# A change to a kernel

A Trainium2 kernel in raw Bass. Each change is traced through the code before it is run; then its result is given, and at the end why.

## The kernel

This version passes the check below. Parts that the changes do not touch are left out, as marked.

~~~python
from contextlib import ExitStack
import concourse.bass as bass
from concourse import mybir
F32 = mybir.dt.float32
BF16 = mybir.dt.bfloat16
F16 = mybir.dt.float16
I32 = mybir.dt.int32
U32 = mybir.dt.uint32
ALU = mybir.AluOpType
ACT = mybir.ActivationFunctionType
AX = mybir.AxisListType
P = 128
MASKED = -1.0e30
EPS = 1e-5
DROP = 4096
def decoder_layer(nc, x, ctx_in, w_qk, w_v, slope, wk, w_xv, bv, wq, bq, wo, bo,
                  gate_w, gate_b, expert_bias, w1, b1, w2, b2, out):
    B, S, D = x.shape
    SK = ctx_in.shape[1]
    E, _, F = w1.shape
    DC = D // P
    KC = 3
    SP_ = SK // KC
    FC = F // P
    N = B * S
    TILES = -(-N // P)
    SLOTS = TILES + E - 1
    COLS = SLOTS + 2
    WE = 2 * DC * F
    QW = WE // 4
    QF = F // 4
    SCALE = float(D) ** -0.5
    assert S <= P and SP_ * KC == SK and SP_ <= P and DC == 2 and FC * D == DC * F
    with ExitStack() as stack:
        def sb(name, shape, dt=F32):
            return stack.enter_context(nc.sbuf_tensor(name, shape, dt))
        def sem(name):
            return stack.enter_context(nc.semaphore(name))
        x2_rows = nc.dram_tensor("x2_rows", [N, D], F32, kind="Internal").ap()
        b2_parts = nc.dram_tensor("b2_parts", [3, E, D], BF16, kind="Internal").ap()
        w_hi = sb("w_hi", [P, E * WE], F16)
        w_lo = sb("w_lo", [P, E * WE], BF16)
        b2_rows = sb("b2_rows", [P, E * D], BF16)
# ... lines 44 to 46 left out
        ones3 = sb("ones3", [P, P], BF16)
# ... lines 48 to 82 left out
        work = sb("work", [P, 5888])
        class Room:
            def __init__(self):
                self.at = 0
            def take(self, rows, *shape, dt=F32):
                n = 1
                for d in shape:
                    n *= d
                words = n if dt == F32 else n // 2
                v = work[0:rows, self.at:self.at + words]
                self.at += words
                assert self.at <= work.shape[1]
                if dt != F32:
                    v = v.bitcast(dt)
                if len(shape) == 2:
                    v = v.rearrange("p (a b) -> p a b", b=shape[1])
                if len(shape) == 3:
                    v = v.rearrange("p (a b c) -> p a b c", b=shape[1], c=shape[2])
                return v
        own = sb("cw_own", [SP_, KC, D])
        room = Room()
# ... lines 104 to 121 left out
        row_out = sb("row_out", [P, COLS], I32)
        slot_expert = sb("slot_expert", [1, COLS], I32)
        slots_used = sb("slots_used", [1, 2], I32)
        idx_in = [sb(f"idx_in{u}", [P, 1], I32) for u in range(2)]
        idx_out = [sb(f"idx_out{u}", [P, 1], I32) for u in range(2)]
        room = Room()
        place16 = room.take(S, B, P, dt=F16)
        slot16 = room.take(S, B, 2, COLS, dt=F16)
        hid = room.take(P, F)
        hid_hi = room.take(P, FC, P, dt=F16)
        hid_lo = room.take(P, FC, P, dt=BF16)
        xg = [room.take(P, D) for u in range(2)]
        xgT_hi = room.take(P, DC, P, dt=F16)
        xgT_lo = room.take(P, DC, P, dt=BF16)
        y3 = room.take(P, D)
        y3n_both = room.take(P, 2 * D)
        y3n = [y3n_both[:, 0:D], y3n_both[:, D:2 * D]]
        x_keep = room.take(P, D)
        bank = [stack.enter_context(nc.psum_tensor(f"bank{n}", [P, 512], F32)) for n in range(8)]
        def cols2(b, n=S):
            return bank[b][:, 0:DC * n].rearrange("p (c n) -> p c n", c=DC)
        names = """x0_in x_in xw_ready ctx_in0 ctx_in1 wqk_in wv_in
            slope_in a_in m_in gate_in b1_in b2_raw_in ident_ready ones_ready
            alibi_flat alibi_ready wide_ready tables_ready
# ... lines 146 to 161 left out
        gathered = [s["gathered0"], s["gathered1"]]
        scattered = [s["scattered0"], s["scattered1"]]
        idx_ready = [s["idx_ready0"], s["idx_ready1"]]
        oidx_ready = [s["oidx_ready0"], s["oidx_ready1"]]
        def waited(e):
            e.sem_inc(s["passed"], 1)
        class Step:
            def __init__(self, t, u):
                self.t, self.u = t, u
                self.n = 2 * t + u
                self.a, self.b, self.c, self.d, self.g = (self.batch(k) for k in range(5))
            def batch(self, k):
                n = self.n - k
                return n if not isinstance(n, int) or 0 <= n < B else None
            def half(self, k):
                side = (self.u - k) % 2
                return side, self.t + (self.u - k - side) // 2
        STAGES = 5
        FIRST = 4
        assert FIRST + E == B + STAGES - 1
        def part(w, e, q):
            return w[:, bass.ds(e * WE + q * QW, QW)]
        def staged(q):
            return stage[:, q * QW:(q + 1) * QW]
        def has_expert(p):
            return not isinstance(p.n, int) or p.n >= FIRST
        FULL = -(-(STAGES - 1) // 2)
        def run_steps(e, step, between=None):
            for n in range(2 * FULL):
                if between:
                    between(n)
                step(Step(n // 2, n % 2))
            with e.Fori(FULL, B // 2) as t:
                for u in range(2):
                    step(Step(t, u))
            for n in range(B, B + STAGES - 1):
                step(Step(n // 2, n % 2))
        block = stack.enter_context(nc.Block())
        @block.sync
        def _(sp):
            def load_ctx(k, step):
                side, before = step.half(k)
                if not (isinstance(before, int) and before == 0):
                    sp.wait_ge(s["ccT_psum"], step.n - k - 1)
                sp.dma_start(cw[side].rearrange("p c d -> p (c d)") if side else cw[side][:, :, :].rearrange("p c d -> p (c d)"),
                             ctx_in[bass.ds(step.n - k, 1), :, :].rearrange("o (p c) d -> (o p) (c d)", c=KC)).then_inc(c_in[side], 16)
            def load_expert(e):
                if isinstance(e, int) and e == 0:
                    sp.wait_ge(s["bx_psum"], 1)
                    sp.wait_ge(s["m_psum"], 1)
                for q in (3, 0, 2, 1):
                    if not (isinstance(e, int) and e == 0):
                        sp.wait_ge(s[f"lo_ready{q}"], e)
                        sp.wait_ge(s[f"hi_ready{q}"], e)
                        waited(sp)
                    if q < 2:
                        src = w1[bass.ds(e, 1), q * P:(q + 1) * P, :].rearrange("o p f -> p (o f)")
                        sp.dma_start(stage[:, q * QW:(q + 1) * QW], src).then_inc(s[f"stage_in{q}"], 16)
                    else:
                        h = q - 2
                        src = w2[bass.ds(e, 1), h * F // 2:(h + 1) * F // 2, :].rearrange("o (c p) d -> p (o c) d", p=P)
                        sp.dma_start(stage[:, q * QW:(q + 1) * QW].rearrange("p (c d) -> p c d", d=D), src).then_inc(s[f"stage_in{q}"], 16)
            def load(name, dst, src):
                sp.dma_start(dst, src, allow_slow_non_contiguous=True).then_inc(s[name], 16)
            def load_weight(name, dst, src):
                load(name, dst, src.rearrange("(c p) e -> p c e", p=P))
            def step(p):
                if p.g is not None:
                    sp.wait_ge(s["x2_ready"], p.g + 1)
                    sp.dma_start(x2_rows[bass.ds(p.g * S, S), :], x2[:, :]).then_inc(s["x2_stored"], 16)
                if p.batch(1) is not None and not (isinstance(p.n, int) and p.n < 3):
                    load_ctx(1, p)
                if not (isinstance(p.n, int) and p.n in (FIRST - 1 + E, *range(FIRST - 1))):
                    load_expert(p.n - FIRST + 1)
            sp.sem_inc(s["x2_stored"], 16)
            load("x0_in", x_all[:, 0, :], x[0])
            load_weight("wqk_in", wqk_s[:, :, :], w_qk)
            load("slope_in", slope_c[:, :], slope.partition_broadcast(S))
            load("x_in", x_all[:, 1:B, :], x[1:B].rearrange("b s d -> s b d"))
            load_weight("wv_in", raw_wv, w_v)
            load_weight("a_in", raw_wq, wq)
            load_weight("a_in", raw_wk, wk)
            load("a_in", bq_col[:, :], bq.rearrange("(c p) -> p c", p=P))
            load_ctx(0, Step(0, 0))
            load_weight("m_in", raw_wo, wo)
            load_weight("m_in", raw_xv, w_xv)
            load("m_in", bv_col[:, :], bv.rearrange("(c p) -> p c", p=P))
            load("m_in", bo_row[:, :], bo.rearrange("(o d) -> o d", o=1))
            load_ctx(0, Step(0, 1))
            load("gate_in", gw_raw[:, :], gate_w)
            load("gate_in", gb_raw[:, 0, :], gate_b.partition_broadcast(S))
            load("gate_in", gb_raw[:, 1, :], expert_bias.partition_broadcast(S))
            load("b1_in", b1_raw[:, :], b1.rearrange("e (c p) -> (e c) p", p=P))
            load("b2_raw_in", b2_raw[:, :], b2)
            run_steps(sp, step)
        @block.gpsimd
        def _(pool):
# ... lines 259 to 262 left out
            def rstd(n, k, rows):
                var = st[0:rows, 8 * n + 2:8 * n + 3]
                pool.wait_ge(s[f"y{n}_agg"], k + 1)
                pool.tensor_tensor(var, var, st[0:rows, 40:41], ALU.add).then_inc(s[f"y{n}_eps"], 1)
                pool.wait_ge(s[f"y{n}_eps"], k + 1)
                pool.tensor_tensor(var, var, st[0:rows, 41:42], ALU.pow).then_inc(s[f"y{n}_rstd"], 1)
            def split_lo(p, q):
                e = p.n - FIRST
                pool.wait_ge(s[f"hi_ready{q}"], e + 1)
                pool.wait_ge(s[f"stage_in{q}"], 16 * (e + 1))
                pool.tensor_tensor(part(w_lo, e, q), staged(q), part(w_hi, e, q), ALU.subtract).then_inc(s[f"lo_ready{q}"], 1)
# ... lines 274 to 285 left out
            pool.memset(ones[:, :], 1.0).then_inc(s["ones_ready"], 1)
            pool.memset(ones3[:, :], 0.0).then_inc(s["ident_ready"], 1)
            pool.memset(ones16[:, :], 1.0).then_inc(s["ones_ready"], 1)
            pool.wait_ge(s["ident_ready"], 3)
            pool.memset(ones3[0:3, :], 1.0).then_inc(s["ones_ready"], 1)
            pool.wait_ge(s["ones_ready"], 8)
            pool.affine_select(out=low16[:, :], in_=ones16[:, :], compare_op=ALU.is_gt, fill=0.0, base=0,
# ... lines 293 to 296 left out
            def copy_x(p):
# ... lines 298 to 302 left out
                pool.tensor_tensor(xw[side][:, :], x_all[:, bass.ds(p.a, 1), :].rearrange("p o d -> p (o d)"),
                                   ones[0:S, 0:1].to_broadcast([S, D]), ALU.mult).then_inc(s["xw_ready"], 1)
            def step(p):
                if p.a is not None:
# ... lines 307 to 310 left out
                    rstd(2, p.g, S)
                if p.c is not None:
                    add_bias(p)
                if has_expert(p):
                    split_lo(p, 0)
                    split_lo(p, 1)
            def between(n):
                if n == 1:
                    pool.memset(b2_rows[:, :].bitcast(F32), 0.0).then_inc(s["b2_zeroed"], 1)
                if n == 3:
                    pool.wait_ge(s["b2_split"], 1)
                    pool.dma_start(b2_parts.rearrange("n e d -> e n d"), b2_split[:, :, :]).then_inc(s["b2_stored"], 16)
            run_steps(pool, step, between)
            pool.wait_ge(s["b2_stored"], 16)
            pool.wait_ge(s["b2_zeroed"], 1)
            pool.dma_start(b2_rows[0:3, :], b2_parts.rearrange("n e d -> n (e d)")).then_inc(s["b2_in"], 16)
            last_row = pool.to_reg(N - 1)
            def gather(u, k):
                pool.wait_ge(idx_ready[u], k + 1)
                waited(pool)
                pool.indirect_dma_start(xg[u], None, x2_rows, bass.IndirectOffsetOnAxis(ap=idx_in[u][:, :].bitcast(U32), axis=0),
                                        bounds_check=last_row, oob_is_err=False).then_inc(gathered[u], 16)
            def keep(u, k):
                pool.wait_ge(gathered[u], 16 * (k + 1))
                pool.wait_ge(s["y3_ready"], 2 * k + u + 1)
                waited(pool)
                pool.tensor_scalar(x_keep, xg[u], 1.0, 0.0, ALU.mult, ALU.add).then_inc(s["kept"], 1)
                pool.wait_ge(s["kept"], 2 * k + u + 1)
                pool.wait_ge(s["xgT_psum"], 2 * k + u + 1)
            pool.wait_ge(s["x2_stored"], 16 * (B + 1))
            gather(0, 0)
            gather(1, 0)
            pool.wait_ge(s["used_ready"], 2)
            used = pool.value_load(slots_used[0:1, 0:1], min_val=TILES, max_val=SLOTS)
            with pool.Fori(0, SLOTS // 2) as t:
                for u in range(2):
                    with pool.If(2 * t + u < used):
                        keep(u, t)
                        gather(u, t + 1)
                        rstd(3, 2 * t + u, P)
                        pool.wait_ge(s["o_ready"], 2 * t + u + 1)
                        pool.wait_ge(oidx_ready[u], t + 1)
                        waited(pool)
                        pool.indirect_dma_start(out.rearrange("b s d -> (b s) d"),
                                                bass.IndirectOffsetOnAxis(ap=idx_out[u][:, :].bitcast(U32), axis=0),
                                                y3n[u], None, bounds_check=last_row, oob_is_err=False).then_inc(scattered[u], 16)
            for u in range(2):
                slots = (used + 1 - u) // 2
                pool.wait_ge(scattered[u], 16 * slots)
                pool.wait_ge(gathered[u], 16 * (slots + 1))
        @block.scalar
        def _(act):
            def copy(dst, src, scale=1.0):
                return act.activation(dst, src, ACT.Copy, scale=scale)
            def split_hi(p, q):
                e = p.n - FIRST
                act.wait_ge(s[f"stage_in{q}"], 16 * (e + 1))
                copy(part(w_hi, e, q), staged(q)).then_inc(s[f"hi_ready{q}"], 1)
            def step(p):
                if p.b is not None:
                    act.wait_ge(s["pT_psum"], p.b + 1)
                    copy(pT[:, :], bank[1][0:S, 0:S]).then_inc(s["pT_ready"], 1)
                if p.d is not None:
                    act.wait_ge(s["pcT_psum"], p.d + 1)
                    copy(pcT[:, :, :], bank[2][0:SP_, 0:KC * S].rearrange("p (c n) -> p c n", c=KC)).then_inc(s["pcT_ready"], 1)
                if p.b is not None:
                    act.wait_ge(s["uT_psum"], p.b + 1)
                    copy(uT[:, :, :], cols2(4)).then_inc(s["uT_ready"], 1)
                if p.a is not None:
                    act.wait_ge(s["xT_psum"], p.a + 1)
                    copy(xT[:, :, :], cols2(0)).then_inc(s["xT_ready"], 1)
                if has_expert(p):
                    split_hi(p, 2)
                if p.d is not None:
                    act.wait_ge(s["ccT_psum"], p.d + 1)
                    copy(ccT[:, :, :], cols2(1)).then_inc(s["ccT_ready"], 1)
                if p.c is not None:
                    act.wait_ge(s["x1T_psum"], p.c + 1)
                    copy(x1T[:, :, :], cols2(3)).then_inc(s["x1T_ready"], 1)
                if p.a is not None:
                    act.wait_ge(s["gT_psum"], p.a + 1)
                    copy(gT[:, :, :], cols2(0), SCALE).then_inc(s["gT_ready"], 1)
                if p.g is not None:
                    act.wait_ge(s["x2T_psum"], p.g + 1)
                    copy(x2T[:, :, :], cols2(7)).then_inc(s["x2T_ready"], 1)
                if p.c is not None:
                    act.wait_ge(s["cT_psum"], p.c + 1)
                    copy(cT[:, 0, :], bank[5][:, 0:SK]).then_inc(s["cT_ready"], 1)
                    act.wait_ge(s["rT_psum"], p.c + 1)
                    act.wait_ge(s["c_ready"], 1)
                    for d in range(DC):
                        act.activation(rT[:, d, :], cols2(2)[:, d, :], ACT.Identity, bias=c_x[:, d:d + 1]).then_inc(s["rT_ready"], 1)
                if p.a is not None:
                    act.wait_ge(s["sc_max"], p.a + 1)
                    act.activation(pr[:, :], sc[:, :], ACT.Exp, bias=st[0:S, 0:1], accum_out=st[0:S, 1:2]).then_inc(s["p_ready"], 1)
                if has_expert(p):
                    split_hi(p, 1)
                if p.c is not None:
                    act.wait_ge(s["sc2_max"], p.c + 1)
                    act.activation(pc[:, :], bank[5][0:S, 0:SK], ACT.Exp, bias=st[0:S, 2:3], accum_out=st[0:S, 3:4]).then_inc(s["pc_ready"], 1)
            def between(n):
                if n == 1:
                    act.wait_ge(s["wvT_psum"], 1)
                    copy(wvT[:, :, :], bank[4][:, :].rearrange("p (c d) -> p c d", c=DC)).then_inc(s["wvT_ready"], 1)
                if n == 2:
                    act.wait_ge(s["a_psum"], 1)
                    copy(a_x[:, :, :], bank[6][:, :].rearrange("p (c d) -> p c d", c=DC), SCALE).then_inc(s["a_ready"], 1)
                    act.wait_ge(s["c_psum"], 1)
                    copy(c_x[:, :], bank[5][:, 0:DC], SCALE).then_inc(s["c_ready"], 1)
                    act.wait_ge(s["woT_psum"], 1)
                    copy(woT, bank[7][:, :].rearrange("p (c d) -> p c d", c=DC)).then_inc(s["woT_ready"], 1)
                if n == 3:
                    act.wait_ge(s["m_psum"], 1)
                    copy(m_x[:, :, :], bank[6][:, :].rearrange("p (c d) -> p c d", c=DC)).then_inc(s["m_ready"], 1)
                    act.wait_ge(s["gwT_psum"], 1)
                    copy(gwT[:, :, :], bank[2][:, 0:DC * E].rearrange("p (c d) -> p c d", c=DC)).then_inc(s["gwT_ready"], 1)
                    act.wait_ge(s["bx_psum"], 1)
                    copy(b_x[:, :], bank[7][0:S, 0:D]).then_inc(s["bx_ready"], 1)
                    copy(b1T[:, :], bank[2][:, DC * E:DC * E + E * FC]).then_inc(s["b1_ready"], 1)
            run_steps(act, step, between)
            def xg_evacuated(n):
                act.wait_ge(s["xgT_psum"], n + 1)
                copy(xgT_hi, cols2(6, P)).then_inc(s["xgT_hi_ready"], 1)
            xg_evacuated(0)
            act.wait_ge(s["b1_ready"], 1)
            act.wait_ge(s["used_ready"], 2)
            used = act.value_load(slots_used[0:1, 0:1], min_val=TILES, max_val=SLOTS)
            with act.Fori(0, SLOTS // 2) as t:
                for u in range(2):
                    n = 2 * t + u
                    with act.If(n < used):
                        e = act.value_load(slot_expert[0:1, bass.ds(n, 1)], min_val=0, max_val=E - 1)
                        for q in range(4):
                            act.wait_ge(s[f"h{q}_psum"], n + 1)
                            for k in range(FC // 4):
                                c = q * FC // 4 + k
                                last = act.activation(hid[:, c * P:(c + 1) * P], bank[q][:, k * P:(k + 1) * P], ACT.Relu,
                                                      bias=b1T[:, bass.ds(e * FC + c, 1)])
                            last.then_inc(s[f"h{q}_ready"], 1)
                        xg_evacuated(n + 1)
        @block.vector
        def _(dve):
            done = [0]
            def link(ins):
                done[0] += 1
                ins.then_inc(s["route"], 1)
                dve.wait_ge(s["route"], done[0])
            dve.wait_ge(s["ones_ready"], 9)
            dve.wait_ge(s["slope_in"], 16)
            dve.tensor_copy(num[:, :], iota_i[0:S, P:2 * P])
            dve.tensor_copy(num16[:, :], iota_i[0:S, P:2 * P])
            link(dve.tensor_copy(sc[:, :], iota_i[0:S, 0:S]))
            dve.tensor_scalar(alibi[:, :], sc[:, :], slope_c[:, 0:1], None, ALU.mult).then_inc(s["alibi_flat"], 1)
            def ln_mean(n, y, rows, k):
                part = st[0:rows, 38 + 6 * n:44 + 6 * n]
                dve.wait_ge(s[f"y{n}_ready"], k + 1 + (n == 3))
                dve.bn_stats(part, y).then_inc(s[f"y{n}_bn"], 1)
            def ln_merge(n, rows, k):
                part = st[0:rows, 38 + 6 * n:44 + 6 * n]
                dve.wait_ge(s[f"y{n}_bn"], k + 1)
                waited(dve)
                dve.bn_aggr(st[0:rows, 8 * n + 1:8 * n + 3], part).then_inc(s[f"y{n}_agg"], 1)
            def ln_apply(n, dst, y, rows, k):
                dve.wait_ge(s[f"y{n}_rstd"], k + 1)
                return dve.tensor_scalar(dst, y, st[0:rows, 8 * n + 1:8 * n + 2], st[0:rows, 8 * n + 2:8 * n + 3],
                                         ALU.subtract, ALU.mult)
            def split_hi(p, q):
                e = p.n - FIRST
                dve.wait_ge(s[f"stage_in{q}"], 16 * (e + 1))
                dve.tensor_copy(part(w_hi, e, q), staged(q)).then_inc(s[f"hi_ready{q}"], 1)
            def split_lo(p, q):
                e = p.n - FIRST
                dve.wait_ge(s[f"hi_ready{q}"], e + 1)
                dve.wait_ge(s[f"stage_in{q}"], 16 * (e + 1))
                dve.tensor_tensor(part(w_lo, e, q), staged(q), part(w_hi, e, q), ALU.subtract).then_inc(s[f"lo_ready{q}"], 1)
            def step(p):
                if p.b is not None:
# ... lines 488 to 492 left out
                if p.c is not None:
                    if not (isinstance(p.c, int) and p.c == 0):
                        dve.wait_ge(s["x1b_ready"], p.c)
                    ln_apply(1, x1[:, :], y1[:, :], S, p.c).then_inc(s["x1_ready"], 1)
                if p.g is not None:
                    dve.wait_ge(s["x2_stored"], 16 * p.g + 16)
                    ln_apply(2, x2[:, :], y2[:, :], S, p.g).then_inc(s["x2_ready"], 1)
                if has_expert(p):
                    split_hi(p, 0)
# ... lines 502 to 522 left out
                if p.b is not None:
# ... lines 524 to 527 left out
                    dve.scalar_tensor_tensor(y1[:, :], bank[4][0:S, 0:D], st[0:S, 4:5],
                                             x_all[:, bass.ds(p.b, 1), :].rearrange("p o d -> p (o d)"),
                                             ALU.mult, ALU.add).then_inc(s["y1_ready"], 1)
                    ln_mean(1, y1[:, :], S, p.b)
                if p.d is not None:
# ... lines 533 to 535 left out
                    dve.scalar_tensor_tensor(y2[:, :], bank[6][0:S, 0:D], st[0:S, 5:6], x1b[p.half(3)[0]][:, :],
                                             ALU.mult, ALU.add).then_inc(s["y2_ready"], 1)
                if p.b is not None:
                    ln_merge(1, S, p.b)
# ... lines 540 to 543 left out
            def between(n):
                if n == 1:
                    dve.wait_ge(s["m_in"], 16 * 4)
                    dve.tensor_copy(bv_wide[:, :, :], bv_col[:, :].unsqueeze(2).to_broadcast([P, DC, S])).then_inc(s["wide_ready"], 1)
                    dve.wait_ge(s["gate_in"], 16 * 3)
                    dve.tensor_tensor(gb[:, :], gb_raw[:, 0, :], gb_raw[:, 1, :], ALU.add).then_inc(s["logit_ready"], 1)
                if n != 2:
                    return
                dve.wait_ge(s["b2_raw_in"], 16)
                hi, mid, low = (b2_split[:, n, :] for n in range(3))
                link(dve.tensor_copy(hi, b2_raw[:, :]))
                link(dve.tensor_tensor(b2_raw[:, :], b2_raw[:, :], hi, ALU.subtract))
                link(dve.tensor_copy(mid, b2_raw[:, :]))
                link(dve.tensor_tensor(b2_raw[:, :], b2_raw[:, :], mid, ALU.subtract))
                dve.tensor_copy(low, b2_raw[:, :]).then_inc(s["b2_split"], 1)
            run_steps(dve, step, between)
            scratch = Room()
            scratch.at = 4800
            def room(*shape):
                return scratch.take(S, *shape)
            order = [0]
            def do(ins, *after):
                order[0] += 1
                ins.then_inc(s["route2"], 1)
                return order[0]
            def need(n):
                dve.wait_ge(s["route2"], n)
            def rows(v, n):
                return v.unsqueeze(1).to_broadcast([S, n, v.shape[-1]])
            def cols(v, n):
                return v.unsqueeze(2).to_broadcast([S, v.shape[-1], n])
# ... lines 575 to 633 left out
            need(do(dve.tensor_tensor(slot16[:, :, 1, :], rows(num[:, 0:COLS], B), cols(slot, COLS), ALU.is_equal)))
            dve.tensor_tensor(slot16[:, :, 0, :], slot16[:, :, 1, :], cols(token, COLS), ALU.mult).then_inc(s["table16_ready"], 1)
            starts = room(COLS, E - 1)
            owner = room(COLS)
# ... lines 638 to 644 left out
            need(a)
            dve.tensor_copy(slot_expert[:, :], owner[0:1, :]).then_inc(s["used_ready"], 1)
            dve.wait_ge(s["table_psum"], 1)
            for u in range(2):
                dve.tensor_copy(idx_in[u][:, :], bank[5][:, u:u + 1]).then_inc(idx_ready[u], 1)
            unused = y3[:, 0:COLS]
            need(do(dve.tensor_scalar(unused, bank[5][:, COLS:2 * COLS], -float(DROP), float(DROP), ALU.mult, ALU.add)))
            do(dve.tensor_copy(row_in[:, :], bank[5][:, 0:COLS]))
            need(do(dve.tensor_tensor(row_out[:, :], bank[5][:, 0:COLS], unused, ALU.add)))
            dve.sem_inc(s["y3_ready"], 1)
            def flat(v):
                return v.rearrange("p c n -> p (c n)")
            def xg_rest(n):
                dve.wait_ge(s["xgT_hi_ready"], n + 1)
                dve.tensor_tensor(xgT_lo, cols2(6, P), xgT_hi, ALU.subtract).then_inc(s["xgT_lo_ready"], 1)
            def y3n_apply(dst, k):
                ln_apply(3, dst, y3, P, k).then_inc(s["o_ready"], 1)
            def slot(t, u):
                n = 2 * t + u
                for q in range(4):
                    at = slice(q * QF, (q + 1) * QF)
                    dve.wait_ge(s[f"h{q}_ready"], n + 1)
                    dve.tensor_copy(flat(hid_hi)[:, at], hid[:, at]).then_inc(s[f"hi{q}_ready"], 1)
                    dve.wait_ge(s[f"hi{q}_ready"], n + 1)
                    dve.tensor_tensor(flat(hid_lo)[:, at], hid[:, at], flat(hid_hi)[:, at], ALU.subtract).then_inc(s[f"lo{q}_ready"], 1)
                    if q == 1 and not (isinstance(n, int) and n == 0):
                        y3n_apply(y3n[1 - u], n - 1)
                dve.tensor_copy(idx_in[u][:, :], row_in[:, bass.ds(n + 2, 1)]).then_inc(idx_ready[u], 1)
                if not (isinstance(t, int) and t == 0):
                    dve.wait_ge(scattered[u], 16 * t)
                dve.tensor_copy(idx_out[u][:, :], row_out[:, bass.ds(n, 1)]).then_inc(oidx_ready[u], 1)
                xg_rest(n + 1)
                dve.wait_ge(s["kept"], n + 1)
                dve.wait_ge(s["y3_psum"], n + 1)
                dve.tensor_tensor(y3, bank[4][:, 0:D], x_keep, ALU.add).then_inc(s["y3_ready"], 1)
                ln_mean(3, y3, P, n)
                ln_merge(3, P, n)
            xg_rest(0)
            dve.wait_ge(s["used_ready"], 2)
            used = dve.value_load(slots_used[0:1, 0:1], min_val=TILES, max_val=SLOTS)
            for u in range(2):
                slot(0, u)
            with dve.Fori(1, SLOTS // 2) as t:
                for u in range(2):
                    with dve.If(2 * t + u < used):
                        slot(t, u)
            y3n_apply(y3n_both[:, bass.ds((used + 1) % 2 * D, D)], used - 1)
        @block.tensor
        def _(pe):
            def mm(dst, lhsT, rhs, k, last):
                return pe.matmul(dst, lhsT, rhs, start=(k == 0), stop=(k == last))
            def project(dst, weights, act_T):
                for e in range(DC):
                    for d in range(DC):
                        last = mm(dst[:, e, :], weights[:, d, e * P:(e + 1) * P], act_T[:, d, :], d, DC - 1)
                return last
            def flip(b, src, rows):
                for d in range(DC):
                    last = pe.transpose(cols2(b, rows)[:, d, :], src[:, d * P:(d + 1) * P], ident[0:rows, 0:rows])
                return last
# ... lines 705 to 785 left out
            def between(n):
                if n == 1:
                    pe.wait_ge(s["wv_in"], 16)
                    flip_weights(4, raw_wv).then_inc(s["wvT_psum"], 1)
                    pe.wait_ge(s["wvT_ready"], 1)
                if n == 2:
                    pe.wait_ge(s["a_in"], 16 * 3)
                    for d in range(DC):
                        for e in range(DC):
                            last = mm(bank[6][:, d * D:(d + 1) * D], raw_wq[:, e, d * P:(d + 1) * P], raw_wk[:, e, :], e, DC - 1)
                    last.then_inc(s["a_psum"], 1)
                    for d in range(DC):
                        for e in range(DC):
                            last = mm(bank[5][:, d:d + 1], raw_wk[:, e, d * P:(d + 1) * P], bq_col[:, e:e + 1], e, DC - 1)
                    last.then_inc(s["c_psum"], 1)
                    pe.wait_ge(s["m_in"], 16 * 4)
                    flip_weights(7, raw_wo).then_inc(s["woT_psum"], 1)
                    pe.wait_ge(s["a_ready"], 1)
                    pe.wait_ge(s["c_ready"], 1)
                if n == 3:
                    pe.wait_ge(s["woT_ready"], 1)
                    for d in range(DC):
                        for e in range(DC):
                            last = mm(bank[6][:, d * D:(d + 1) * D], raw_xv[:, e, d * P:(d + 1) * P], woT[:, e, :], e, DC - 1)
                    last.then_inc(s["m_psum"], 1)
                    pe.wait_ge(s["gate_in"], 16 * 3)
                    for d in range(DC):
                        last = pe.transpose(bank[2][:, d * E:(d + 1) * E], gw_raw[:, d * P:(d + 1) * P], ident[0:E, 0:E])
                    pe.wait_ge(s["b1_in"], 16)
                    pe.transpose(bank[2][:, DC * E:DC * E + E * FC], b1_raw[:, :], ident[0:E * FC, 0:E * FC]).then_inc(s["gwT_psum"], 1)
                    pe.wait_ge(s["wide_ready"], 1)
                    pe.wait_ge(s["ones_ready"], 9)
                    for e in range(DC):
                        mm(bank[7][0:S, 0:D], bv_wide[:, e, :], woT[:, e, :], e, DC)
                    mm(bank[7][0:S, 0:D], ones[0:1, 0:S], bo_row[:, :], DC, DC).then_inc(s["bx_psum"], 1)
                    for name in ("m_ready", "gwT_ready", "bx_ready", "b1_ready"):
                        pe.wait_ge(s[name], 1)
# ... lines 823 to 834 left out
            for b in range(B):
                last = mm(bank[5][:, 0:2 * COLS], place16[:, b, :], slot16[:, b, :, :].rearrange("p t c -> p (t c)"), b, B - 1)
            last.then_inc(s["table_psum"], 1)
            def flip_rows(u, k):
                pe.wait_ge(gathered[u], 16 * (k + 1))
                flip(6, xg[u], P).then_inc(s["xgT_psum"], 1)
            flip_rows(0, 0)
            pe.wait_ge(s["used_ready"], 2)
            pe.wait_ge(s["b2_in"], 16)
            for q in range(4):
                pe.wait_ge(s[f"hi_ready{q}"], E)
                pe.wait_ge(s[f"lo_ready{q}"], E)
            used = pe.value_load(slots_used[0:1, 0:1], min_val=TILES, max_val=SLOTS)
            def slot(t, u):
                n = 2 * t + u
                e = pe.value_load(slot_expert[0:1, bass.ds(n, 1)], min_val=0, max_val=E - 1)
                pe.wait_ge(s["xgT_hi_ready"], n + 1)
                pe.wait_ge(s["xgT_lo_ready"], n + 1)
                for q in range(4):
                    for k in range(FC // 4):
                        c = q * FC // 4 + k
                        for d in range(DC):
                            at = bass.ds(e * WE + d * F + c * P, P)
                            dst = bank[q][:, k * P:(k + 1) * P]
                            pe.matmul(dst, w_hi[:, at], xgT_hi[:, d, :], start=(d == 0), stop=False)
                            pe.matmul(dst, w_hi[:, at], xgT_lo[:, d, :], start=False, stop=False)
                            last = pe.matmul(dst, w_lo[:, at], xgT_hi[:, d, :], start=False, stop=(d == DC - 1))
                    last.then_inc(s[f"h{q}_psum"], 1)
                flip_rows(1 - u, t + u)
                pe.wait_ge(s["y3_ready"], n + 1)
                for c in range(FC):
                    if c % (FC // 4) == 0:
                        pe.wait_ge(s[f"hi{c * 4 // FC}_ready"], n + 1)
                        pe.wait_ge(s[f"lo{c * 4 // FC}_ready"], n + 1)
                    at = bass.ds(e * WE + DC * F + c * D, D)
                    pe.matmul(bank[4][:, 0:D], hid_hi[:, c, :], w_hi[:, at], start=(c == 0), stop=False)
                    pe.matmul(bank[4][:, 0:D], hid_lo[:, c, :], w_hi[:, at], start=False, stop=False)
                    pe.matmul(bank[4][:, 0:D], hid_hi[:, c, :], w_lo[:, at], start=False, stop=False)
                pe.matmul(bank[4][:, 0:D], ones3[:, :], b2_rows[:, bass.ds(e * D, D)], start=False, stop=True).then_inc(s["y3_psum"], 1)
            with pe.Fori(0, SLOTS // 2) as t:
                for u in range(2):
                    with pe.If(2 * t + u < used):
                        slot(t, u)
_INS = ["x", "ctx_1024", "L0_attn_W_qk", "L0_attn_W_v", "L0_attn_alibi_slope", "L0_xattn_Wk", "L0_xattn_Wv",
        "L0_xattn_bv", "L0_xattn_Wq", "L0_xattn_bq", "L0_xattn_Wo", "L0_xattn_bo", "L0_ffn_gate_w", "L0_ffn_gate_b",
        "L0_ffn_expert_bias", "L0_ffn_w1", "L0_ffn_b1", "L0_ffn_w2", "L0_ffn_b2"]
def kernel(**inputs):
    import numpy as np
    import concourse.bacc as bacc
    from concourse.bass_utils import run_bass_kernel_spmd
    nc = bacc.Bacc("TRN2", target_bir_lowering=False, num_devices=1)
    arrays, args = {}, []
    for name in _INS:
        a = np.ascontiguousarray(inputs[name])
        arrays[f"in_{name}"] = a
        args.append(nc.dram_tensor(f"in_{name}", a.shape, mybir.dt.from_np(a.dtype), kind="ExternalInput").ap())
    out = nc.dram_tensor("out_0", inputs["x"].shape, F32, kind="ExternalOutput").ap()
# ... lines 892 to 895 left out
~~~

## The check

Each version is built for the chip and then run in the instruction-level simulator with its race detector on. The run must end, and the outputs must be finite and agree with the reference within bounds. A version can fail by a data race, a semaphore race, a deadlock, NaN or inf, wrong values, a read of memory that it has not written, or a refusal by the build. The simulator fills memory that was never written with NaN and refuses most reads of bytes that still belong to an earlier tile.

## Change 1, to the kernel above

~~~diff
--- before.py
+++ after.py
@@ -25,7 +25,7 @@
     N = B * S
     TILES = -(-N // P)
     SLOTS = TILES + E - 1
-    COLS = SLOTS + 2
+    COLS = SLOTS + 4
     WE = 2 * DC * F
     QW = WE // 4
     QF = F // 4
@@ -125,18 +125,21 @@
         idx_in = [sb(f"idx_in{u}", [P, 1], I32) for u in range(2)]
         idx_out = [sb(f"idx_out{u}", [P, 1], I32) for u in range(2)]
         room = Room()
-        place16 = room.take(S, B, P, dt=F16)
-        slot16 = room.take(S, B, 2, COLS, dt=F16)
         hid = room.take(P, F)
-        hid_hi = room.take(P, FC, P, dt=F16)
-        hid_lo = room.take(P, FC, P, dt=BF16)
+        hid_hi_both = room.take(P, 2 * F, dt=F16)
+        hid_lo_both = room.take(P, 2 * F, dt=BF16)
+        hid_hi = [hid_hi_both[:, u * F:(u + 1) * F] for u in range(2)]
+        hid_lo = [hid_lo_both[:, u * F:(u + 1) * F] for u in range(2)]
+        routing_end = room.at
         xg = [room.take(P, D) for u in range(2)]
-        xgT_hi = room.take(P, DC, P, dt=F16)
-        xgT_lo = room.take(P, DC, P, dt=BF16)
+        xgT_hi = [room.take(P, DC, P, dt=F16) for u in range(2)]
+        xgT_lo = [room.take(P, DC, P, dt=BF16) for u in range(2)]
         y3 = room.take(P, D)
-        y3n_both = room.take(P, 2 * D)
-        y3n = [y3n_both[:, 0:D], y3n_both[:, D:2 * D]]
-        x_keep = room.take(P, D)
+        y3n = [room.take(P, D) for u in range(2)]
+        x_keep = [room.take(P, D) for u in range(2)]
+        routing = Room()
+        place16 = routing.take(S, B, P, dt=F16)
+        slot16 = routing.take(S, B, 2, COLS, dt=F16)
         bank = [stack.enter_context(nc.psum_tensor(f"bank{n}", [P, 512], F32)) for n in range(8)]
         def cols2(b, n=S):
             return bank[b][:, 0:DC * n].rearrange("p (c n) -> p c n", c=DC)
@@ -184,7 +187,9 @@
         def staged(q):
             return stage[:, q * QW:(q + 1) * QW]
         def has_expert(p):
-            return not isinstance(p.n, int) or p.n >= FIRST
+            return not isinstance(p.n, int) or FIRST <= p.n < B + STAGES - 2
+        def has_last_expert(p):
+            return isinstance(p.n, int) and p.n == B + STAGES - 2
         FULL = -(-(STAGES - 1) // 2)
         def run_steps(e, step, between=None):
             for n in range(2 * FULL):
@@ -314,6 +319,9 @@
                 if has_expert(p):
                     split_lo(p, 0)
                     split_lo(p, 1)
+                if has_last_expert(p):
+                    for q in (3, 0, 2, 1):
+                        split_lo(p, q)
             def between(n):
                 if n == 1:
                     pool.memset(b2_rows[:, :].bitcast(F32), 0.0).then_inc(s["b2_zeroed"], 1)
@@ -330,30 +338,38 @@
                 waited(pool)
                 pool.indirect_dma_start(xg[u], None, x2_rows, bass.IndirectOffsetOnAxis(ap=idx_in[u][:, :].bitcast(U32), axis=0),
                                         bounds_check=last_row, oob_is_err=False).then_inc(gathered[u], 16)
-            def keep(u, k):
-                pool.wait_ge(gathered[u], 16 * (k + 1))
-                pool.wait_ge(s["y3_ready"], 2 * k + u + 1)
+            def rows_in(t, u):
+                n = 2 * t + u
+                pool.wait_ge(gathered[u], 16 * (t + 1))
+                pool.wait_ge(s["y3_ready"], n + 1)
                 waited(pool)
-                pool.tensor_scalar(x_keep, xg[u], 1.0, 0.0, ALU.mult, ALU.add).then_inc(s["kept"], 1)
-                pool.wait_ge(s["kept"], 2 * k + u + 1)
-                pool.wait_ge(s["xgT_psum"], 2 * k + u + 1)
+                pool.tensor_scalar(x_keep[u], xg[u], 1.0, 0.0, ALU.mult, ALU.add).then_inc(s["kept"], 1)
+                pool.wait_ge(s["kept"], n + 1)
+                pool.wait_ge(s["xgT_psum"], n + 1)
+                gather(u, t + 1)
+            def rows_out(t, u):
+                pool.wait_ge(s["o_ready"], 2 * t + u + 1)
+                pool.wait_ge(oidx_ready[u], t + 1)
+                waited(pool)
+                pool.indirect_dma_start(out.rearrange("b s d -> (b s) d"),
+                                        bass.IndirectOffsetOnAxis(ap=idx_out[u][:, :].bitcast(U32), axis=0),
+                                        y3n[u], None, bounds_check=last_row, oob_is_err=False).then_inc(scattered[u], 16)
             pool.wait_ge(s["x2_stored"], 16 * (B + 1))
             gather(0, 0)
             gather(1, 0)
             pool.wait_ge(s["used_ready"], 2)
             used = pool.value_load(slots_used[0:1, 0:1], min_val=TILES, max_val=SLOTS)
-            with pool.Fori(0, SLOTS // 2) as t:
+            for u in range(2):
+                rows_in(0, u)
+            with pool.Fori(1, SLOTS // 2 + 1) as t:
                 for u in range(2):
-                    with pool.If(2 * t + u < used):
-                        keep(u, t)
-                        gather(u, t + 1)
-                        rstd(3, 2 * t + u, P)
-                        pool.wait_ge(s["o_ready"], 2 * t + u + 1)
-                        pool.wait_ge(oidx_ready[u], t + 1)
-                        waited(pool)
-                        pool.indirect_dma_start(out.rearrange("b s d -> (b s) d"),
-                                                bass.IndirectOffsetOnAxis(ap=idx_out[u][:, :].bitcast(U32), axis=0),
-                                                y3n[u], None, bounds_check=last_row, oob_is_err=False).then_inc(scattered[u], 16)
+                    n = 2 * t + u
+                    with pool.If(n < used + 2):
+                        rstd(3, n - 2, P)
+                    with pool.If(n < used):
+                        rows_in(t, u)
+                    with pool.If(n < used + 2):
+                        rows_out(t - 1, u)
             for u in range(2):
                 slots = (used + 1 - u) // 2
                 pool.wait_ge(scattered[u], 16 * slots)
@@ -408,6 +424,9 @@
                 if p.c is not None:
                     act.wait_ge(s["sc2_max"], p.c + 1)
                     act.activation(pc[:, :], bank[5][0:S, 0:SK], ACT.Exp, bias=st[0:S, 2:3], accum_out=st[0:S, 3:4]).then_inc(s["pc_ready"], 1)
+                if has_last_expert(p):
+                    for q in (3, 0, 2, 1):
+                        split_hi(p, q)
             def between(n):
                 if n == 1:
                     act.wait_ge(s["wvT_psum"], 1)
@@ -428,10 +447,10 @@
                     copy(b_x[:, :], bank[7][0:S, 0:D]).then_inc(s["bx_ready"], 1)
                     copy(b1T[:, :], bank[2][:, DC * E:DC * E + E * FC]).then_inc(s["b1_ready"], 1)
             run_steps(act, step, between)
-            def xg_evacuated(n):
+            def rows_hi(n, u):
                 act.wait_ge(s["xgT_psum"], n + 1)
-                copy(xgT_hi, cols2(6, P)).then_inc(s["xgT_hi_ready"], 1)
-            xg_evacuated(0)
+                copy(xgT_hi[u], cols2(6, P)).then_inc(s["xgT_hi_ready"], 1)
+            rows_hi(0, 0)
             act.wait_ge(s["b1_ready"], 1)
             act.wait_ge(s["used_ready"], 2)
             used = act.value_load(slots_used[0:1, 0:1], min_val=TILES, max_val=SLOTS)
@@ -447,7 +466,8 @@
                                 last = act.activation(hid[:, c * P:(c + 1) * P], bank[q][:, k * P:(k + 1) * P], ACT.Relu,
                                                       bias=b1T[:, bass.ds(e * FC + c, 1)])
                             last.then_inc(s[f"h{q}_ready"], 1)
-                        xg_evacuated(n + 1)
+                            if q == 1:
+                                rows_hi(n + 1, 1 - u)
         @block.vector
         def _(dve):
             done = [0]
@@ -463,7 +483,7 @@
             dve.tensor_scalar(alibi[:, :], sc[:, :], slope_c[:, 0:1], None, ALU.mult).then_inc(s["alibi_flat"], 1)
             def ln_mean(n, y, rows, k):
                 part = st[0:rows, 38 + 6 * n:44 + 6 * n]
-                dve.wait_ge(s[f"y{n}_ready"], k + 1 + (n == 3))
+                dve.wait_ge(s[f"y{n}_ready"], k + 1 + 2 * (n == 3))
                 dve.bn_stats(part, y).then_inc(s[f"y{n}_bn"], 1)
             def ln_merge(n, rows, k):
                 part = st[0:rows, 38 + 6 * n:44 + 6 * n]
@@ -557,10 +577,10 @@
                 link(dve.tensor_tensor(b2_raw[:, :], b2_raw[:, :], mid, ALU.subtract))
                 dve.tensor_copy(low, b2_raw[:, :]).then_inc(s["b2_split"], 1)
             run_steps(dve, step, between)
-            scratch = Room()
-            scratch.at = 4800
             def room(*shape):
-                return scratch.take(S, *shape)
+                v = routing.take(S, *shape)
+                assert routing.at <= routing_end
+                return v
             order = [0]
             def do(ins, *after):
                 order[0] += 1
@@ -651,44 +671,53 @@
             need(do(dve.tensor_scalar(unused, bank[5][:, COLS:2 * COLS], -float(DROP), float(DROP), ALU.mult, ALU.add)))
             do(dve.tensor_copy(row_in[:, :], bank[5][:, 0:COLS]))
             need(do(dve.tensor_tensor(row_out[:, :], bank[5][:, 0:COLS], unused, ALU.add)))
-            dve.sem_inc(s["y3_ready"], 1)
-            def flat(v):
-                return v.rearrange("p c n -> p (c n)")
-            def xg_rest(n):
+            dve.sem_inc(s["y3_ready"], 2)
+            def rows_lo(n, u):
                 dve.wait_ge(s["xgT_hi_ready"], n + 1)
-                dve.tensor_tensor(xgT_lo, cols2(6, P), xgT_hi, ALU.subtract).then_inc(s["xgT_lo_ready"], 1)
-            def y3n_apply(dst, k):
-                ln_apply(3, dst, y3, P, k).then_inc(s["o_ready"], 1)
-            def slot(t, u):
-                n = 2 * t + u
-                for q in range(4):
-                    at = slice(q * QF, (q + 1) * QF)
-                    dve.wait_ge(s[f"h{q}_ready"], n + 1)
-                    dve.tensor_copy(flat(hid_hi)[:, at], hid[:, at]).then_inc(s[f"hi{q}_ready"], 1)
-                    dve.wait_ge(s[f"hi{q}_ready"], n + 1)
-                    dve.tensor_tensor(flat(hid_lo)[:, at], hid[:, at], flat(hid_hi)[:, at], ALU.subtract).then_inc(s[f"lo{q}_ready"], 1)
-                    if q == 1 and not (isinstance(n, int) and n == 0):
-                        y3n_apply(y3n[1 - u], n - 1)
+                dve.tensor_tensor(xgT_lo[u], cols2(6, P), xgT_hi[u], ALU.subtract).then_inc(s["xgT_lo_ready"], 1)
+            def split_hidden(n, u, q):
+                at = slice(q * QF, (q + 1) * QF)
+                dve.wait_ge(s[f"h{q}_ready"], n + 1)
+                dve.tensor_copy(hid_hi[u][:, at], hid[:, at]).then_inc(s[f"hi{q}_ready"], 1)
+                dve.wait_ge(s[f"hi{q}_ready"], n + 1)
+                dve.tensor_tensor(hid_lo[u][:, at], hid[:, at], hid_hi[u][:, at], ALU.subtract).then_inc(s[f"lo{q}_ready"], 1)
+            def second_half(n, u):
+                rows_lo(n + 1, 1 - u)
+                split_hidden(n, u, 2)
+                split_hidden(n, u, 3)
                 dve.tensor_copy(idx_in[u][:, :], row_in[:, bass.ds(n + 2, 1)]).then_inc(idx_ready[u], 1)
+            def residual(n, u, t):
                 if not (isinstance(t, int) and t == 0):
                     dve.wait_ge(scattered[u], 16 * t)
                 dve.tensor_copy(idx_out[u][:, :], row_out[:, bass.ds(n, 1)]).then_inc(oidx_ready[u], 1)
-                xg_rest(n + 1)
+                if not (isinstance(n, int) and n == 0):
+                    dve.wait_ge(s["o_ready"], n)
                 dve.wait_ge(s["kept"], n + 1)
                 dve.wait_ge(s["y3_psum"], n + 1)
-                dve.tensor_tensor(y3, bank[4][:, 0:D], x_keep, ALU.add).then_inc(s["y3_ready"], 1)
+                dve.tensor_tensor(y3, bank[4][:, 0:D], x_keep[u], ALU.add).then_inc(s["y3_ready"], 1)
                 ln_mean(3, y3, P, n)
                 ln_merge(3, P, n)
-            xg_rest(0)
+            rows_lo(0, 0)
             dve.wait_ge(s["used_ready"], 2)
             used = dve.value_load(slots_used[0:1, 0:1], min_val=TILES, max_val=SLOTS)
             for u in range(2):
-                slot(0, u)
-            with dve.Fori(1, SLOTS // 2) as t:
+                split_hidden(u, u, 0)
+                split_hidden(u, u, 1)
+                second_half(u, u)
+                if u == 1:
+                    residual(0, 0, 0)
+            with dve.Fori(1, SLOTS // 2 + 1) as t:
                 for u in range(2):
-                    with dve.If(2 * t + u < used):
-                        slot(t, u)
-            y3n_apply(y3n_both[:, bass.ds((used + 1) % 2 * D, D)], used - 1)
+                    n = 2 * t + u
+                    with dve.If(n < used):
+                        split_hidden(n, u, 0)
+                        split_hidden(n, u, 1)
+                    with dve.If(n < used + 2):
+                        ln_apply(3, y3n[u], y3, P, n - 2).then_inc(s["o_ready"], 1)
+                    with dve.If(n < used):
+                        second_half(n, u)
+                    with dve.If(n < used + 1):
+                        residual(n - 1, 1 - u, t - 1 + u)
         @block.tensor
         def _(pe):
             def mm(dst, lhsT, rhs, k, last):
@@ -838,43 +867,67 @@
             def flip_rows(u, k):
                 pe.wait_ge(gathered[u], 16 * (k + 1))
                 flip(6, xg[u], P).then_inc(s["xgT_psum"], 1)
-            flip_rows(0, 0)
             pe.wait_ge(s["used_ready"], 2)
             pe.wait_ge(s["b2_in"], 16)
             for q in range(4):
                 pe.wait_ge(s[f"hi_ready{q}"], E)
                 pe.wait_ge(s[f"lo_ready{q}"], E)
             used = pe.value_load(slots_used[0:1, 0:1], min_val=TILES, max_val=SLOTS)
+            flip_rows(0, 0)
+            def expert_of(n):
+                return pe.value_load(slot_expert[0:1, bass.ds(n, 1)], min_val=0, max_val=E - 1)
+            def first_product(e, u, c, d):
+                q, k = divmod(c, FC // 4)
+                at = bass.ds(e * WE + d * F + c * P, P)
+                dst = bank[q][:, k * P:(k + 1) * P]
+                pe.matmul(dst, w_hi[:, at], xgT_hi[u][:, d, :], start=(d == 0), stop=False)
+                pe.matmul(dst, w_hi[:, at], xgT_lo[u][:, d, :], start=False, stop=False)
+                last = pe.matmul(dst, w_lo[:, at], xgT_hi[u][:, d, :], start=False, stop=(d == DC - 1))
+                if d == DC - 1 and k == FC // 4 - 1:
+                    last.then_inc(s[f"h{q}_psum"], 1)
+            def second_product(e, hi, lo, n, c, parts=(0, 1, 2)):
+                at = bass.ds(e * WE + DC * F + c * D, D)
+                if 0 in parts and c == 0:
+                    pe.wait_ge(s["y3_ready"], n + 2)
+                if 0 in parts and c % (FC // 4) == 0:
+                    pe.wait_ge(s[f"hi{c * 4 // FC}_ready"], n + 1)
+                    pe.wait_ge(s[f"lo{c * 4 // FC}_ready"], n + 1)
+                for a, w in [((hi, w_hi), (lo, w_hi), (hi, w_lo))[k] for k in parts]:
+                    pe.matmul(bank[4][:, 0:D], a[:, c * P:(c + 1) * P], w[:, at], start=(c == 0 and a is hi and w is w_hi), stop=False)
+            def second_bias(e):
+                pe.matmul(bank[4][:, 0:D], ones3[:, :], b2_rows[:, bass.ds(e * D, D)], start=False, stop=True).then_inc(s["y3_psum"], 1)
             def slot(t, u):
                 n = 2 * t + u
-                e = pe.value_load(slot_expert[0:1, bass.ds(n, 1)], min_val=0, max_val=E - 1)
+                before = not (isinstance(n, int) and n == 0)
+                e = expert_of(n)
+                if before:
+                    e_before = expert_of(n - 1)
                 pe.wait_ge(s["xgT_hi_ready"], n + 1)
                 pe.wait_ge(s["xgT_lo_ready"], n + 1)
-                for q in range(4):
-                    for k in range(FC // 4):
-                        c = q * FC // 4 + k
-                        for d in range(DC):
-                            at = bass.ds(e * WE + d * F + c * P, P)
-                            dst = bank[q][:, k * P:(k + 1) * P]
-                            pe.matmul(dst, w_hi[:, at], xgT_hi[:, d, :], start=(d == 0), stop=False)
-                            pe.matmul(dst, w_hi[:, at], xgT_lo[:, d, :], start=False, stop=False)
-                            last = pe.matmul(dst, w_lo[:, at], xgT_hi[:, d, :], start=False, stop=(d == DC - 1))
-                    last.then_inc(s[f"h{q}_psum"], 1)
-                flip_rows(1 - u, t + u)
-                pe.wait_ge(s["y3_ready"], n + 1)
                 for c in range(FC):
-                    if c % (FC // 4) == 0:
-                        pe.wait_ge(s[f"hi{c * 4 // FC}_ready"], n + 1)
-                        pe.wait_ge(s[f"lo{c * 4 // FC}_ready"], n + 1)
-                    at = bass.ds(e * WE + DC * F + c * D, D)
-                    pe.matmul(bank[4][:, 0:D], hid_hi[:, c, :], w_hi[:, at], start=(c == 0), stop=False)
-                    pe.matmul(bank[4][:, 0:D], hid_lo[:, c, :], w_hi[:, at], start=False, stop=False)
-                    pe.matmul(bank[4][:, 0:D], hid_hi[:, c, :], w_lo[:, at], start=False, stop=False)
-                pe.matmul(bank[4][:, 0:D], ones3[:, :], b2_rows[:, bass.ds(e * D, D)], start=False, stop=True).then_inc(s["y3_psum"], 1)
-            with pe.Fori(0, SLOTS // 2) as t:
+                    if before and c % (FC // 4) == 0:
+                        pe.wait_ge(s[f"h{c * 4 // FC}_ready"], n)
+                    first_product(e, u, c, 0)
+                    if before:
+                        second_product(e_before, hid_hi[1 - u], hid_lo[1 - u], n - 1, c, (0,))
+                    first_product(e, u, c, 1)
+                    if before:
+                        second_product(e_before, hid_hi[1 - u], hid_lo[1 - u], n - 1, c, (1, 2))
+                    if c == FC // 2 - 1:
+                        flip_rows(1 - u, t + u)
+                if before:
+                    second_bias(e_before)
+            for u in range(2):
+                slot(0, u)
+            with pe.Fori(1, SLOTS // 2) as t:
                 for u in range(2):
                     with pe.If(2 * t + u < used):
                         slot(t, u)
+            e = expert_of(used - 1)
+            at = bass.ds((used + 1) % 2 * F, F)
+            for c in range(FC):
+                second_product(e, hid_hi_both[:, at], hid_lo_both[:, at], used - 1, c)
+            second_bias(e)
 _INS = ["x", "ctx_1024", "L0_attn_W_qk", "L0_attn_W_v", "L0_attn_alibi_slope", "L0_xattn_Wk", "L0_xattn_Wv",
         "L0_xattn_bv", "L0_xattn_Wq", "L0_xattn_bq", "L0_xattn_Wo", "L0_xattn_bo", "L0_ffn_gate_w", "L0_ffn_gate_b",
         "L0_ffn_expert_bias", "L0_ffn_w1", "L0_ffn_b1", "L0_ffn_w2", "L0_ffn_b2"]
~~~

### Trace

1. The diff, hunk by hunk:
 - `COLS` grows by 2. This affects `row_in`, `row_out`, `slot_expert`, `slot16` and `bank[5][:, 0:2 * COLS]`.
 - In `work`, `hid_hi`, `hid_lo`, `xgT_hi`, `xgT_lo` and `x_keep` become pairs. `place16`, `slot16` and the routing scratch move under one `routing` room.
 - `has_expert` drops the last step. `has_last_expert` gives all four quarters to Pool (`split_lo`) and Activation (`split_hi`).
 - Pool: `keep` and the loop body become `rows_in` and `rows_out`, with a lag of two slots.
 - Activation: `rows_hi` moves after q == 1.
 - Vector: `ln_mean` adds 2, `sem_inc(s["y3_ready"], 2)`, and the loop becomes a pipeline up to `SLOTS // 2 + 1`.
 - Tensor: the first product of n is interleaved with the second product of n-1, and a tail follows the loop.

2. Space in `work`. D = 256. The new words are hid F, `hid_hi_both` F, `hid_lo_both` F, xg 512, xgT_hi 256, xgT_lo 256, y3 256, y3n 512 and x_keep 512, so 3F + 2304. F is not printed. The old layout had 2F + 1792 plus the routing tables in 5888 words. At F = 1024 the new sum is 5376, which fits, and at 512 it is smaller. `routing_end` is 3F. With F = 1024 and E = B = 8, place16 takes 512 words, slot16 about 150, and the old scratch at most 5888 - 4800 = 1088, which is about 1750 of 3072. A larger B with a small F could trip the assert, but nothing printed fixes such a shape.

3. Does the routing scratch, now under `hid` and `hid_hi`, survive until its last read? Its last printed read is `dve.tensor_copy(slot_expert[:, :], owner[0:1, :])`, which increments `used_ready`. Activation waits `used_ready` 2 before it writes `hid`. place16 and slot16 are read by the `table_psum` matmuls. Activation writes `hid` only after `h0_psum`, a later matmul, and the Trainium skill's TensorE page states that matmuls complete in program order. Closed on this side. On the other side are the attention-phase tenants of lines 104 to 121, which are left out. place16 already started at offset 0, and the scratch starts after Vector's last step.

4. The last expert. Activation increments `hi_ready0` for the E-th time, while Vector made the first E-1 increments. Can the two mix? Activation first waits `stage_in0` at 16E. SP issues that load only after `wait_ge(s["hi_ready0"], E-1)` and the `lo_ready0` wait, so the order holds. Pool waits `hi_ready{q}` E before reading w_hi. Tensor waits all eight semaphores at E. SP loads in the order 3, 0, 2, 1 and both users follow it. Vector's share of the splits is partly left out, in lines 502 to 522.

5. First trips. `y3_ready` starts at 2. Tensor slot 0 waits `xgT_hi_ready` 1 and `xgT_lo_ready` 1, fills banks 0 and 1, and flips slot 1 into bank 6 after c = FC/2-1; both readers of bank 6 have finished, by those two waits. Activation evacuates q 0 and 1, then `rows_hi(1, 1)`. Vector splits q 0 and 1, then `rows_lo(1, 1)`, then q 2 and 3, then sets `idx_ready[0]` to 2. Pool's `rows_in(0, 0)` needs `y3_ready` 1, `kept` 1, `xgT_psum` 1 and `idx_ready[0]` 2, and all arrive. `rows_in(0, 1)` needs `y3_ready` 2 and `xgT_psum` 2, from slot 0's flip.

6. Tensor slot 1. `y3_ready` >= 0 + 2 holds at once. It waits `h0_ready` 1 before bank 0 is rewritten, and `hi0_ready` and `lo0_ready` 1 before the second product. At its end `y3_psum` is 1. Vector finishes slot 1 with `residual(0, 0, 0)` after `kept` 1 and `y3_psum` 1, raising `y3_ready` to 3, which is what `ln_mean` waits for (0 + 1 + 2).

7. A middle trip, n = 4 (t = 2, u = 0).
 - Pool's `rstd(3, 2)` needs `y3_agg` 3, from `residual(2)` in Vector's trip 3.
 - `rows_in` needs `y3_ready` 5 = 2 + 3 residuals (0, 1, 2), so x_keep[0] of slot 2 has been read before it is replaced.
 - Its gather needs `idx_ready[0]` 4. The increments are one from setup and one each from slots 0, 2 and 4, and Vector can reach the last because `ln_apply(2)` needs only the `rstd` that Pool ran first.
 - `rows_out(1, 0)` needs `o_ready` 3 (applies 0, 1, 2) and `oidx_ready[0]` 2 (residuals 0 and 2).

 Tensor slot 4 needs `y3_ready` 5 for the second product of 3, and the gather for slot 5, issued by Pool's trip 3. No wait points forward in a cycle.

8. Is y3n[0] rewritten under its scatter? `ln_apply` of slot 2 follows `residual(2, 0, 1)`, which waited `scattered[0]` 16, the scatter of slot 0. The same wait covers idx_out[0]. At t = 1, u = 0 the call is `residual(1, 1, 0)` with a runtime threshold of 0, which is met at once; no earlier scatter of side 1 exists.

9. Is y3 or `st` overwritten too early? `residual(m)` waits `o_ready` m, meaning apply m-1 has completed. The next `bn_aggr` comes later still, so mean and rstd have been read. Here the completion semaphore secures such reads.

10. Single `hid`. Activation rewrites quarter q of slot n after `h{q}_psum` n+1. Tensor increments that only after `second_product(..., (0,))` at the quarter's first c has waited `hi{q}_ready` and `lo{q}_ready` n. This holds because part 0 comes before `first_product(e, u, c, 1)`. Closed.

11. Paired buffers. Vector writes hid_hi[u] of n after `h{q}_ready` n+1. That implies Tensor is inside slot n, past slot n-1, where side u was last read. xgT_hi[1-u] for n+1 is written after slot n's flip; its readers were Tensor slot n-1 and `rows_lo`, already waited for.

12. PSUM groups. In banks 0 to 3, c closes with d = 1 before c+1 starts. The interleaved products go to bank 4, another zero region, so no start clears an open group. In bank 4, `start` is true only for c == 0 with `a is hi and w is w_hi`, and parts (1, 2) never match both. Bank 4 is rewritten only after `y3_ready` n + 2, the residual of n-1. Dtypes remain fp16 and bf16 as before.

13. Last trips, U = used. Tensor's loop stops at U-1. The tail loads expert U-1, takes side (U+1) % 2, which equals (U-1) % 2, and waits `y3_ready` U+1 from `residual(U-2)` in Vector's trip U-1. Vector's trip U does `ln_apply(U-2)` and `residual(U-1)`, and trip U+1 does `ln_apply(U-1)`. The loop reaches n = SLOTS + 1 for even SLOTS, which covers U+1. Pool scatters U-2 and U-1 in the same trips, and its final counts match: `slots` scatters and `slots + 1` gathers per side.

14. Bounds and index reuse. `row_in[:, bass.ds(n + 2, 1)]` under the longer loop may name column SLOTS + 3, and COLS is SLOTS + 4, so it fits. idx_in[u] is rewritten after slot n's gather is known complete through Tensor's flip and the `h` semaphores.

15. Start of the expert phase. Tensor's first flip now follows `used_ready` 2, `b2_in` and the weight waits. Vector gives `used_ready` before it waits `table_psum`, and Pool issues the b2 load before the gathers and after its own splits. Activation waits in `rows_hi(0, 0)` only after its last `split_hi`. No cycle.

16. Weighing. No fault follows from the printed lines. The riskiest new access is Activation's overwrite of the single `hid` while slots overlap, closed by the `hi`/`lo` waits in `second_product` ahead of the `h{q}_psum` increment. What remains is the unseen tenants of `work` beneath the moved scratch, and the unseen sizes. The forecast is a pass.

Verdict before the run: it passes the check (chance of passing: 77 in 100).

### Result

The version passed the check.

## Why change 1 passed

A near version failed with a data race:

~~~text
RaceCondition: Single-core race (core 0)
WRITE(work) without proper synchronization with prior op READ(work) which is DVE instruction #362, but this WRITE is only synchronized with DVE instructions through #361.
[cut]
~~~

From that version to this one:

~~~diff
--- before.py
+++ after.py
@@ -691,4 +691,6 @@
                     dve.wait_ge(scattered[u], 16 * t)
                 dve.tensor_copy(idx_out[u][:, :], row_out[:, bass.ds(n, 1)]).then_inc(oidx_ready[u], 1)
+                if not (isinstance(n, int) and n == 0):
+                    dve.wait_ge(s["o_ready"], n)
                 dve.wait_ge(s["kept"], n + 1)
                 dve.wait_ge(s["y3_psum"], n + 1)
~~~

The change splits applying slot m-1 from computing the residual of slot m, yet `y3` stays single. The easiest break is `dve.tensor_tensor(y3, ...)` in `residual` overwriting `y3` while `ln_apply` still reads it. `dve.wait_ge(s["o_ready"], n)` closes this: `o_ready` n means applies 0 to n-1 have completed.

The near version differs only by lacking that wait. Its message reports a WRITE of `work` ordered with DVE only through #361, while the READ is #362. The message does not name the pair; it is likely the `y3` write against the read in `ln_apply`. The likely place is the drain trip n = used. There `split_hidden` and `second_half` are skipped, so the apply directly follows the previous trip's `bn_aggr` (likely #361), and no later self-wait covers it. The remaining waits do not help: `kept` and `y3_psum` for that slot can both be met before the apply completes.

The old kernel had at least two covers. Pool waited for `o_ready` of slot n-1 before `keep` of slot n. Its `y3_psum` also needed `hi2_ready`, which was produced after the apply. The rule, that a same-engine overwrite on Vector needs proper synchronization with the earlier read, comes from the message. The Trainium skill's Vector page measures only stale read-after-write, so harm from this write-after-read on a chip is not run.

The trace in hindsight. The forecast was right. Step 9 decided it: it found `residual(m)` waiting for `o_ready` m and so apply m-1 complete, the exact wait whose removal failed. It did not single out the drain trip, where the wait matters most, and step 16 ranked the single `hid` as riskier. The sums 3F + 2304 and 2F + 1792, the threshold `y3_ready` 5 at n = 4 and the tail's U+1 all recount correctly. Steps 2 and 3 rested on guessed sizes and the unseen tenants of `work`, and step 4 on partly unseen Vector splits. The pass settles these for the tested shapes.

To carry over. When a pipeline delays a read of a single buffer and guards its stages with separate conditions, check in the drain trips that a completion wait still orders the last read before the next write, even when both are on one engine.
